# A change to a kernel

A Trainium2 kernel in raw Bass. Each change is traced through the code before it is run; then its result is given, and at the end why.

## The inputs

From the reference program:

~~~python
kernel_name = 'mk_hybrid_d2_jaxref_r8_38f5f3'
~~~

The reference program's inputs, by name, type and shape:

~~~text
L0_attn_a_x: float32 [4, 512, 128]
L0_attn_a_Q: float32 [64, 128, 16]
L0_attn_a_K: float32 [64, 128, 16]
L0_attn_a_V: float32 [64, 128, 16]
L0_attn_a_W: float32 [128, 64, 16]
L0_attn_b_gain: float32 []
L0_attn_b_w_q: float32 [128, 128]
L0_attn_b_w_k: float32 [128, 128]
L0_attn_b_w_v: float32 [128, 128]
L0_attn_b_w_o: float32 [128, 128]
L0_ffn_Wqkv: float32 [6, 128, 3072]
L0_ffn_q_scale: float32 [6, 64]
L0_ffn_k_scale: float32 [6, 64]
L0_ffn_Wo: float32 [6, 1024, 128]
L0_ffn_ln_g: float32 [6, 128]
L0_ffn_ln_b: float32 [6, 128]
L0_ffn_W1: float32 [6, 128, 682]
L0_ffn_b1: float32 [6, 682]
L0_ffn_W2: float32 [6, 341, 128]
L0_ffn_b2: float32 [6, 128]
L1_attn_a_w_qkv: float32 [128, 384]
L1_attn_a_w_out: float32 [128, 128]
L1_attn_a_b_out: float32 [128]
L1_attn_b_W: float32 [128, 128]
L1_attn_b_proj: float32 [128]
L1_attn_b_concat_w: float32 [128, 256]
L1_attn_b_concat_b: float32 [128]
L1_ffn_w_gate: float32 [16, 128]
L1_ffn_w1_e: float32 [16, 64, 128]
L1_ffn_w3_e: float32 [16, 64, 128]
L1_ffn_w2_e: float32 [16, 128, 64]
L1_ffn_w1_s: float32 [128, 128]
L1_ffn_w3_s: float32 [128, 128]
L1_ffn_w2_s: float32 [128, 128]
~~~

## The kernel

This version passes the check below. Parts that the changes do not touch are left out, as marked.

~~~python
from contextlib import ExitStack
import numpy as np
import concourse.bass as bass
from concourse import mybir
F32 = mybir.dt.float32
BF16 = mybir.dt.bfloat16
ALU = mybir.AluOpType
ACT = mybir.ActivationFunctionType
AX = mybir.AxisListType
P = 128
D = 128
B, S = 4, 512
TPB = S // P
NT = B * TPB
NEG = -1.0e30
LN_EPS = 1e-5
def wait(eng, sem, value):
    if isinstance(value, int) and value <= 0:
        return
    eng.wait_ge(sem, value)
def slot(t):
    return (t // TPB) * (TPB + 1) + t % TPB + 1
class Pool_:
    def __init__(self, nc, ctx, tag):
        self.nc, self.ctx, self.tag = nc, ctx, tag
    def sb(self, name, shape, dt=F32):
        return self.ctx.enter_context(self.nc.sbuf_tensor(f"{self.tag}_{name}", shape, dt))
    def ps(self, name, shape, dt=F32):
        return self.ctx.enter_context(self.nc.psum_tensor(f"{self.tag}_{name}", shape, dt))
    def sem(self, name):
        return self.ctx.enter_context(self.nc.semaphore(f"{self.tag}_{name}"))
def layernorm(nc, tag, src, dst):
    with ExitStack() as ctx:
        new = Pool_(nc, ctx, tag)
        stats = new.sb("stats", [P, NT, 6])
        mean_var = new.sb("mean_var", [P, NT, 2])
        log_var = new.sb("log_var", [P, NT])
        rstd = new.sb("rstd", [P, NT])
        stats_ready, moments_ready, eps_added, rstd_ready, centred, dve_chain = (
            new.sem(n) for n in ("stats", "moments", "eps_added", "rstd_ready", "centred", "chain"))
        block = ctx.enter_context(nc.Block())
        @block.vector
        def _(dve):
            for t in range(NT):
                dve.bn_stats(stats[:, t, :], src[:, slot(t), :]).then_inc(stats_ready, 1)
            for t in range(NT):
                dve.wait_ge(stats_ready, t + 1)
                dve.bn_aggr(mean_var[:, t, :], stats[:, t, :]).then_inc(moments_ready, 1)
            dve.wait_ge(moments_ready, NT)
            dve.tensor_scalar(log_var[:, :], mean_var[:, :, 1], LN_EPS, None, ALU.add).then_inc(eps_added, 1)
            dve.wait_ge(rstd_ready, 2)
            for t in range(NT):
                dve.tensor_scalar(dst[:, slot(t), :], src[:, slot(t), :], mean_var[:, t, 0:1],
                                  rstd[:, t:t + 1], ALU.subtract, ALU.mult).then_inc(centred, 1)
        @block.scalar
        def _(act):
            act.wait_ge(eps_added, 1)
# ... lines 58 to 63 stand in the diff
KEYS = WINDOW + P
WINDOWS = P // WINDOW
SEEN = 2 * WINDOW
PAIRS = HEADS // 2
FF_CHUNKS = [(0, 128), (128, 128), (256, FF - 256)]
def rotary_base():
# ... lines 70 to 74 left out
    base = ((half + np.float32(0.4 * DH)) / np.float32(1.4 * DH)).astype(np.float32)
    scale = (base[None, :] ** ((t - S // 2) / (WINDOW // 2))[:, None]).astype(np.float32)
    scale = np.concatenate([scale, scale], -1)
    cos, sin = np.cos(freqs), np.sin(freqs)
# ... lines 79 to 103 stand in the diff
    with ExitStack() as ctx:
        new = Pool_(nc, ctx, tag)
        w_qk = new.sb("w_qk", [P, 2, 2 * INNER])
        w_v = new.sb("w_v", [P, 2, INNER])
        w_o = new.sb("w_o", [P, PAIRS, D])
# ... lines 109 to 115 left out
        centre = new.sb("centre", [P, P])
# ... lines 117 to 121 left out
        R = new.sb("R", [P, B, S + 1])
# ... lines 123 to 140 left out
        rstd = new.sb("rstd", [P, S])
# ... lines 142 to 145 left out
        ps_s = new.ps("ps_s", [P, 1024])
        ps_m = [new.ps(f"ps_m{n}", [P, 512]) for n in range(2)]
# ... lines 148 to 156 stand in the diff
         o_ready, y_full, x1_ready) = (new.sem(n) for n in (
             "s_full", "max_ready", "diff_ready", "exp_ready", "sum_ready", "inv_ready", "p_ready", "pT_full",
             "pT_ready", "pv_done", "o_ready", "y_full", "x1_ready"))
        (cen_full, msq_ready, var_full, mlog_ready, rstd_ready, xg_ready, xn_ready, g_full, gelu_ready, u_full,
# ... lines 161 to 166 stand in the diff
                self.s, self.k, n = s, k, TPB * s + k
                self.i, self.a, self.o, self.w, self.p = n, n - 1, n - 2, n - 3, k % 2
                self.front, self.attend, self.out, self.add = (0 <= n - lag < STEPS for lag in range(4))
                self.m = s - 1 if k == 3 else s - 2
                self.mlp = 0 <= self.m < SUPER
                self.ws = s if k == 3 else s - 1
# ... lines 173 to 211 left out
                def copy(q, row, w, at, n):
                    for u in range(2):
                        sp.dma_start(values[SEEN * u + at:SEEN * u + at + n, p, w, :],
                                     v_rows[row:row + n, q, u, :]).then_inc(done, 16)
# ... lines 216 to 249 left out
        def _(pool):
# ... lines 251 to 315 left out
            def step(t):
# ... lines 317 to 326 left out
                if t.front:
# ... lines 328 to 330 left out
                    norm_qk(i, 1)
            pool.wait_ge(base_loaded, 48)
# ... lines 333 to 343 stand in the diff
                tab = table[:, s // B, k, 2 * g:2 * g + 2, :]
                cos = tab[:, 0, :].unsqueeze(1).to_broadcast([P, HEADS, DH])
                wait(dve, squared, 4 * i + 2 * g + 2)
                wait(dve, summed, 2 * i + g)
                dve.tensor_tensor(cos_part[:, :].rearrange("p (h e) -> p h e", e=DH),
                                  ps_f[:, :].rearrange("p (h e) -> p h e", e=DH), cos, ALU.mult)
# ... lines 350 to 369 left out
            def shifted_logits(a, pa):
                bank = ps_s[:, :].rearrange("p (c k) -> p c k", k=SEEN)
# ... lines 372 to 391 left out
            def step(t):
# ... lines 393 to 424 left out
                for e in exits(s, k):
                    at = slot(TPB * (e % B))
                    wait(dve, exit_full, e - SUPER + 5)
                    for n in range(2):
                        dims = slice(DH * n, DH * n + DH)
                        last = dve.tensor_tensor(
# ... lines 431 to 436 stand in the diff
        @block.scalar
        def _(act):
            def square(i, c):
                wait(act, proj_full, 4 * i + c + 1)
                wait(act, sumsq_ready, 2 * i + c // 2)
                act.activation(squares[:, c % 2, :], ps_f[:, 512 * (c % 2):512 * (c % 2) + 512],
                               ACT.Square).then_inc(squared, 1)
# ... lines 444 to 457 left out
            def step(t):
# ... lines 459 to 501 left out
                if t.front:
# ... lines 503 to 507 left out
                    act.activation(v_rows[:, p, :, :].rearrange("p u x -> p (u x)"), ps_f[:, :],
                                   ACT.Copy).then_inc(v_ready, 1)
                if t.attend:
                    wait(act, diff_ready, a + 1)
                    act.activation(probs[:, 1 - p, :, :], probs[:, 1 - p, :, :], ACT.Exp).then_inc(exp_ready, 1)
                if t.mlp and k == 0:
# ... lines 514 to 519 stand in the diff
        @block.tensor
        def _(pe):
            def project(s, k, c):
                i = TPB * s + k
                pe.matmul(ps_f[:, 512 * (c % 2):512 * (c % 2) + 512], R[:, s % B, P * k:P * k + P],
                          w_qk[:, s % 2, 512 * c:512 * c + 512], start=True, stop=True).then_inc(proj_full, 1)
# ... lines 526 to 533 left out
            def scores(a, j):
                pa, bank = j % 2, ps_s[:, :].rearrange("p (h x) -> p h x", h=2)
# ... lines 536 to 540 left out
                for c in range(PAIRS):
                    for w in range(WINDOWS):
                        q = slice(WINDOW * w, WINDOW * w + WINDOW)
                        for h in range(2):
                            rows = slice(DH * h, DH * h + DH)
                            at = P * pa + WINDOW * (w - 1)
# ... lines 547 to 576 left out
            def step(t):
# ... lines 578 to 662 left out
                for e in exits(s, k):
                    wait(pe, x_ready, B + e + 1)
                    wait(pe, v_ready, STEPS)
                    wait(pe, added, e - SUPER + 4)
                    for n in range(2):
                        for j in range(TPB):
# ... lines 669 to 679 stand in the diff
    with ExitStack() as ctx:
        new = Pool_(nc, ctx, tag)
        banks = [new.ps(f"bank{b}", [P, TPB, P]) for b in range(B)]
        turned, copied = new.sem("turned"), new.sem("copied")
        block = ctx.enter_context(nc.Block())
        @block.tensor
        def _(pe):
            for b in range(B):
                for j in range(TPB):
                    last = pe.transpose(banks[b][:, j, :], Y[:, slot(TPB * b + j), :], ident[:, :])
                last.then_inc(turned, 1)
        @block.vector
        def _(dve):
# ... lines 693 to 764 stand in the diff
        neg_max = new.sb("neg_max", [P, 2, 2])
        row_sum = new.sb("row_sum", [P, 2, 2])
# ... lines 767 to 769 left out
        oT = new.sb("oT", [P, S])
        ps_x = new.ps("ps_x", [P, 512])
# ... lines 772 to 781 stand in the diff
        block = ctx.enter_context(nc.Block())
        class Now:
            def __init__(self, i):
                self.i, self.a, self.o = i, i - 1, i - 2
                self.front = i < STEPS
                self.out = 2 <= i
            def has(self, slot):
# ... lines 789 to 795 left out
        def _(sp):
            def load(i, p):
                done = (w_loaded0, w_loaded1)[p]
                sp.dma_start(w_pair[:, p, :, :], dram["a_qkv"][i % PAIRS]).then_inc(done, 16)
            def load_out(i, p):
                done = (out_loaded0, out_loaded1)[p]
# ... lines 802 to 831 stand in the diff
                    wait(dve, s_full, 2 * u + h + 1)
                    wait(dve, exp_ready, 2 * (u - 2) + h + 1)
                    dve.tensor_reduce(neg_max[:, t % 2, h:h + 1], ps_s[t % 2][h][:, 0:cols(t)], AX.X, ALU.max,
                                      negate=True).then_inc(max_ready, 1)
            def normalize(a, t):
# ... lines 837 to 841 left out
                for h in range(2):
                    dve.tensor_scalar(probs[:, t % TPB, h, 0:cols(t)], probs[:, t % TPB, h, 0:cols(t)],
# ... lines 844 to 851 stand in the diff
                    if s.has(t - 1):
                        normalize(a, t - 1)
                    if s.front and t == 1:
                        wait(dve, k_full, i + 1)
                        wait(dve, s_full, 2 * TPB * (i - 1))
                        dve.tensor_copy(kT[:, p, :], ps_x[:, :]).then_inc(k_ready, 1)
                    if s.front and t == 2:
                        wait(dve, v_full, i + 1)
                        wait(dve, pv_done, TPB * (i - 1))
                        dve.tensor_copy(v[:, p, :, :], ps_x[:, :].rearrange("p (j e) -> p j e", e=P)).then_inc(v_ready, 1)
                    if s.out and t == 3:
                        wait(dve, z_full, o + 1)
                        tiles = X[:, 5 * (o // PAIRS) + 1:5 * (o // PAIRS) + 5, :]
                        wait(dve, x_added, o)
# ... lines 866 to 871 stand in the diff
            def exp(a, t):
                u = TPB * a + t
                for h in range(2):
# ... lines 875 to 877 left out
                    act.activation(probs[:, t, h, 0:cols(t)], ps_s[t % 2][h][:, 0:cols(t)], ACT.Exp,
# ... lines 879 to 887 left out
            def step(s, p):
                i, a, o = s.i, s.a, s.o
                for t in range(TPB):
# ... lines 891 to 894 left out
                    if s.front and t == 0:
                        wait(act, q_full, i + 1)
                        wait(act, s_full, 2 * TPB * (i - 1))
                        act.activation(qT[:, p, :], ps_x[:, :], ACT.Copy, scale=1.0 / P).then_inc(q_ready, 1)
                    if s.out and t == 2:
# ... lines 900 to 905 stand in the diff
            def scores(a, p, t):
                u = TPB * a + t
                if t == 0:
                    wait(pe, q_ready, a + 1)
                    wait(pe, k_ready, a + 1)
# ... lines 911 to 927 left out
            def weigh_values(a, p, t):
# ... lines 929 to 931 left out
                if k == 0:
                    wait(pe, o_ready, (a if t == 0 else a - 1))
                    wait(pe, v_ready, (a + 1 if t == 0 else a))
                for c in range(k + 1):
                    for h in range(2):
                        last = pe.matmul(ps_o[DH * h:DH * h + DH, P * k:P * k + P], v[:, p, c, DH * h:DH * h + DH],
                                         probsT[:, t % 2, h, P * c:P * c + P], start=(c == 0), stop=(c == k))
# ... lines 939 to 944 stand in the diff
                    if s.has(t - 2):
                        turn(a, t - 2)
                    if s.has(t - 3):
# ... lines 948 to 965 stand in the diff
                        wait(pe, (out_loaded0, out_loaded1)[p], 16 * (o // 2 + 1))
                        wait(pe, o_ready, o + 1)
                        wait(pe, v_ready, i + 1 if s.front else STEPS)
                        wait(pe, x_added, o)
                        for t_ in range(TPB):
# ... lines 971 to 977 stand in the diff
def block_diagonal(pool, tile_, size, done, inside, outside):
# ... lines 979 to 981 left out
    pool.affine_select(out=tile_, in_=tile_, compare_op=ALU.is_ge, fill=outside, base=0,
# ... lines 983 to 986 left out
def channel_attention(nc, tag, X, Y, ident, dram):
    GROUPS = TPB * 2 * HEADS
    MIX = 0.5 / np.sqrt(0.5)
    with ExitStack() as ctx:
        new = Pool_(nc, ctx, tag)
        YT = new.sb("YT", [P, NT, P])
# ... lines 993 to 1012 left out
        made = new.sem("made")
# ... lines 1014 to 1019 left out
        block = ctx.enter_context(nc.Block())
        SCALE = float(1.0 / np.sqrt(np.float32(S)))
        @block.gpsimd
        def _(pool):
            block_diagonal(pool, block_mask[:, :, :], HD_B, made, 0.0, NEG)
# ... lines 1025 to 1065 left out
        def _(act):
            for b in range(B):
                act.wait_ge(qkv_full, b + 1)
                for bank in range(2):
                    last = act.activation(sq[:, 512 * bank:512 * bank + 512],
                                          ps_qk[:, 2 * bank:2 * bank + 2, :, :].rearrange("p j w d -> p (j w d)"),
                                          ACT.Square)
                last.then_inc(squared, 1)
                act.wait_ge(summed, b + 1)
                act.activation(ss[:, :], ss[:, :], ACT.Sqrt).then_inc(rooted, 1)
                act.activation(vT[:, :], ps_v[:, :], ACT.Copy).then_inc(v_ready, 1)
                act.wait_ge(max_ready, b + 1)
                act.activation(probs[:, :], logits[:, :], ACT.Exp, bias=neg_max[:, 0:1],
                               accum_out=row_sum[:, 0:1]).then_inc(exp_ready, 1)
                act.wait_ge(o_full, b + 1)
                act.activation(oT[:, :], ps_o[:, :], ACT.Copy).then_inc(o_ready, 1)
# ... lines 1082 to 1106 left out
        new = Pool_(nc, ctx, tag)
# ... lines 1108 to 1112 left out
        (loaded, squared, summed, rooted, chain, scaled, turned) = (new.sem(n) for n in (
            "loaded", "squared", "summed", "rooted", "chain", "scaled", "turned"))
        block = ctx.enter_context(nc.Block())
        @block.sync
        def _(sp):
            sp.dma_start(w[:, :, :], dram["b_w"].rearrange("n o e -> o n e")).then_inc(loaded, 16)
            sp.dma_start(gain[:, :], dram["b_gain"].partition_broadcast(P)).then_inc(loaded, 16)
        @block.scalar
        def _(act):
            act.wait_ge(summed, 1)
            act.activation(norm[:, :], norm[:, :], ACT.Sqrt).then_inc(rooted, 1)
# ... lines 1124 to 1143 left out
        def _(pe):
            pe.wait_ge(scaled, 4)
            for n in range(4):
                last = pe.transpose(ps_w[:, n, :], w[:, n, :], ident[:, :])
            last.then_inc(turned, 1)
HALF_WIN, WIN = 32, 64
# ... lines 1150 to 1152 left out
def window_attention(nc, tag, X, Y, ident, identb, dram):
    SPAN = S + 2 * HALF_WIN
# ... lines 1155 to 1158 left out
    QUAD, WIDTH = 4, 2 * (DH_W + 1)
    HALF = HEADS // 2
    with ExitStack() as ctx:
        new = Pool_(nc, ctx, tag)
        padded = new.sb("padded", [P, B, SPAN])
# ... lines 1164 to 1182 left out
        oT = new.sb("oT", [P, P])
        ps_s = new.ps("ps_s", [P, QUAD, 512])
# ... lines 1185 to 1198 stand in the diff
            def __init__(self, n):
                self.a, self.o, self.w = n, n - 1, n - 2
                self.attend, self.out, self.add = n < NT, 0 <= n - 1 < NT, 0 <= n - 2 < NT
                self.b = n // TPB + 1
                self.q = n % TPB == 0 and self.b < B
                self.k = n % TPB == 1 and self.b < B
# ... lines 1205 to 1214 left out
        def _(sp):
            sp.dma_start(w_qkv[:, :, :].rearrange("p a d -> p (a d)"), dram["w_qkv"]).then_inc(w_loaded, 16)
            sp.dma_start(w_out[:, :], dram["w_out"]).then_inc(out_loaded, 16)
            sp.dma_start(bias[:, :], dram["w_bias"].partition_broadcast(P)).then_inc(out_loaded, 16)
        @block.gpsimd
        def _(pool):
# ... lines 1221 to 1266 left out
            def step(t):
# ... lines 1268 to 1288 left out
                if t.add:
                    wait(pool, out_loaded, 32)
                    pool.tensor_tensor(X[:, slot(w), :], X[:, slot(w), :], bias[:, :], ALU.add).then_inc(biased, 1)
            run(step)
        @block.vector
        def _(dve):
            for r in range(QUAD):
# ... lines 1296 to 1305 stand in the diff
            dve.memset(values[0:LOCAL, :, :, :, DH_W:DH_W + 1], 1.0).then_inc(placed, 1)
            dve.memset(values[LOCAL:KEYS_W, :, :, :, WIDTH - 1:WIDTH], 1.0).then_inc(placed, 1)
# ... lines 1308 to 1342 left out
        def _(act):
# ... lines 1344 to 1347 left out
            def copy_k(b):
                wait(act, k_full, b + 1)
                wait(act, s_full, 2 * TPB * (b - 1))
                act.activation(kT[:, b % 2, HALF_WIN:HALF_WIN + S], ps_p[:, :], ACT.Copy).then_inc(k_ready, 1)
            def copy_pT(o, h):
                wait(act, pT_full, 2 * o + h + 1)
                wait(act, pv_done, o - 1)
                act.activation(probsT[:, o % 2, HALF * h:HALF * h + HALF, :].rearrange("p h t -> p (h t)"),
                               ps_t[0:KEYS_W, :], ACT.Copy).then_inc(pT_ready, 1)
            def exp(a, h):
# ... lines 1358 to 1367 stand in the diff
            act.activation(vg[LOCAL:KEYS_W, :, :, :].rearrange("p b h e -> p (b h e)"), ps_o[LOCAL:KEYS_W, :],
                           ACT.Copy).then_inc(vg_ready, 1)
# ... lines 1370 to 1394 left out
        def _(pe):
# ... lines 1396 to 1408 left out
            def scores(a, h):
# ... lines 1410 to 1428 left out
                for m in range(QUAD):
                    for c in range(BLOCKS_W):
                        block_ = slice(HALF_WIN * c, HALF_WIN * c + HALF_WIN)
                        at = P * j + HALF_WIN * c
# ... lines 1433 to 1444 left out
            def weigh_values(o):
                for x in range(HEADS):
                    for c in range(BLOCKS_W):
                        block_ = slice(HALF_WIN * c, HALF_WIN * c + HALF_WIN)
                        last = pe.matmul(ps_o[block_, WIDTH * x:WIDTH * x + WIDTH], probsT[:, o % 2, x, block_],
# ... lines 1450 to 1461 stand in the diff
            for b in range(B):
                tokens = padded[:, b, HALF_WIN:HALF_WIN + S].rearrange("p (g x) -> p g x", x=WIN)[:, :, 0]
                last = pe.matmul(ps_o[LOCAL:KEYS_W, P * b:P * b + P], tokens, w_qkv[:, 2, :], start=True, stop=True,
                                 tile_position=(0, LOCAL))
            last.then_inc(vg_full, 1)
            pe.wait_ge(made, MADE)
            pe.wait_ge(quartered, QUAD)
# ... lines 1469 to 1511 left out
EXPERTS, EXPERT_FF, GROUPS, TOP_GROUPS, TOP_K = 16, 64, 4, 2, 4
PER_GROUP = EXPERTS // GROUPS
BLOCKS = EXPERTS + 2
WIDE = BLOCKS * EXPERT_FF
# ... lines 1516 to 1523 left out
        new = Pool_(nc, ctx, tag)
        YT = new.sb("YT", [P, NT, P])
# ... lines 1526 to 1544 left out
        normed = Normed(nc, new, X, Y, ident, [ps_t[0], ps_t[1], ps_out[1], ps_u[1]],
                        lambda b: [(YT[:, TPB * b:TPB * b + TPB, :].rearrange("p j t -> p (j t)"), slice(0, P))])
        (made, gate_full, scored, chain, combined) = (new.sem(n) for n in (
            "made", "gate_full", "scored", "chain", "combined"))
# ... lines 1549 to 1551 left out
        block = ctx.enter_context(nc.Block())
# ... lines 1553 to 1714 left out
        new = Pool_(nc, ctx, tag)
        YT = new.sb("YT", [P, NT, P])
# ... lines 1717 to 1737 left out
        block = ctx.enter_context(nc.Block())
        CHAIN = 11
        @block.sync
        def _(sp):
            sp.dma_start(w[:, :], dram["t_w"]).then_inc(loaded, 16)
            sp.dma_start(proj[:, :], dram["t_proj"].partition_broadcast(P)).then_inc(loaded, 16)
            sp.dma_start(w_cat[:, :, :], dram["t_cat"].rearrange("(a p) h -> p a h", p=P)).then_inc(loaded, 16)
            sp.dma_start(bias[:, :], dram["t_bias"].partition_broadcast(P)).then_inc(loaded, 16)
# ... lines 1746 to 1785 left out
        def _(act):
            for j in range(TPB):
                act.wait_ge(h_full, j + 1)
                act.activation(hp[:, :, :], ps_h[:, :, :], ACT.Tanh).then_inc(tanh_ready, 1)
                act.wait_ge(max_ready, j + 1)
                act.activation(prob[:, 0, 0:2], score[:, 0:2], ACT.Exp, bias=neg_max[:, 0:1],
                               accum_out=total[:, 0:1])
                act.activation(prob[:, 0, 2:3], score[:, 2:3], ACT.Copy, scale=0.0)
                act.activation(prob[:, 1, :], score[:, :], ACT.Exp, bias=neg_max[:, 1:2],
                               accum_out=total[:, 1:2]).then_inc(exp_ready, 1)
                act.wait_ge(biased, j + 1)
                act.activation(res[:, :, :], res[:, :, :], ACT.Tanh).then_inc(out_ready, 1)
# ... lines 1798 to 1816 left out
        new = Pool_(nc, ctx, "load")
        loaded, made = new.sem("loaded"), new.sem("made")
        block = ctx.enter_context(nc.Block())
        @block.sync
        def _(sp):
            for b in range(B):
                sp.dma_start(X[:, 5 * b + 1:5 * b + 5, :],
                             dram["x"][b].rearrange("(j p) d -> p j d", p=P)).then_inc(loaded, 16)
            sp.wait_ge(loaded, 16 * B)
            w_gate, w_g, w_u, w_d, weights_loaded = moe
            sp.dma_start(w_gate[:, :], dram["m_gate"]).then_inc(weights_loaded, 16)
            sp.dma_start(w_g[:, :], dram["m_g"]).then_inc(weights_loaded, 16)
            sp.dma_start(w_u[:, :], dram["m_u"]).then_inc(weights_loaded, 16)
            sp.dma_start(w_d[:, :, :], dram["m_d"].rearrange("(c p) d -> p c d", p=P)).then_inc(weights_loaded, 16)
        @block.gpsimd
        def _(pool):
            pool.memset(ident[:, :], 0.0).then_inc(made, 1)
            pool.wait_ge(made, 1)
            pool.affine_select(out=ident[:, :], in_=ident[:, :], compare_op=ALU.not_equal, fill=1.0, base=0,
                               pattern=[[-1, P]], channel_multiplier=1).then_inc(made, 1)
            pool.wait_ge(made, 2)
            pool.tensor_copy(identb[:, :], ident[:, :])
        @block.vector
        def _(dve):
            for b in range(B):
                dve.memset(X[:, 5 * b, :], 0.0)
# ... lines 1843 to 1845 left out
        block = ctx.enter_context(nc.Block())
        @block.sync
        def _(sp):
            for b in range(B):
                sp.dma_start(out[b].rearrange("(j p) d -> p j d", p=P),
                             X[:, 5 * b + 1:5 * b + 5, :]).then_inc(stored, 16)
            sp.wait_ge(stored, 16 * B)
# ... lines 1853 to 1881 left out
def build(nc, dram, out):
    with ExitStack() as ctx:
        new = Pool_(nc, ctx, "all")
        X = new.sb("X", [P, B * (TPB + 1), D])
        Y = new.sb("Y", [P, B * (TPB + 1), D])
        ident = new.sb("ident", [P, P])
        identb = new.sb("identb", [P, P], BF16)
        table = new.sb("table", [P, DEPTH, TPB, 4, DH])
        moe = (new.sb("m_gate", [P, EXPERTS]), new.sb("m_g", [P, WIDE]), new.sb("m_u", [P, WIDE]),
               new.sb("m_d", [P, CHUNKS * TURNS, D]), new.sem("m_loaded"))
        load_stream(nc, dram, X, ident, identb, moe)
        with ExitStack() as zero_ctx:
            block = zero_ctx.enter_context(nc.Block())
            @block.gpsimd
            def _(pool):
                for b in range(B):
# ... lines 1898 to 1910 stand in the diff
            elif stage == "window":
                window_attention(nc, stage, X, Y, ident, identb, dram)
            elif stage.startswith("moe"):
                experts(nc, stage, X, Y, ident, dram, moe)
            elif stage == "attn_t":
                time_attention(nc, stage, X, Y, ident, dram)
# ... lines 1917 to 1921 left out
        block = ctx.enter_context(nc.Block())
        @block.gpsimd
        def _(pool):
            pool.sem_clear(range(ids[0], ids[-1] + 1))
# ... lines 1926 to 1945 left out
    arrays, dram = {}, {}
# ... lines 1947 to 1949 left out
        dram[name] = nc.dram_tensor(f"in_{name}", v.shape, _mybir.dt.from_np(v.dtype), kind="ExternalInput").ap()
# ... lines 1951 to 1954 left out
~~~

## The check

Each version is built for the chip and then run in the instruction-level simulator with its race detector on. The run must end, and the outputs must be finite and agree with the reference within bounds. A version can fail by a data race, a semaphore race, a deadlock, NaN or inf, wrong values, a read of memory that it has not written, or a refusal by the build. The simulator fills memory that was never written with NaN and refuses most reads of bytes that still belong to an earlier tile.

## Change 1, to the kernel above

~~~diff
--- before.py
+++ after.py
@@ -58,6 +58,63 @@
             act.activation(rstd[:, :], log_var[:, :], ACT.Ln).then_inc(rstd_ready, 1)
             act.wait_ge(rstd_ready, 1)
             act.activation(rstd[:, :], rstd[:, :], ACT.Exp, scale=-0.5).then_inc(rstd_ready, 1)
+class Normed:
+    def __init__(self, nc, new, X, Y, ident, banks, outs, copied=None):
+        self.X, self.Y, self.ident, self.banks, self.outs = X, Y, ident, banks, outs
+        self.stats = new.sb("n_stats", [P, NT, 6])
+        self.mean_var = new.sb("n_mean_var", [P, NT, 2])
+        self.log_var = new.sb("n_log_var", [P, NT])
+        self.rstd = new.sb("n_rstd", [P, NT])
+        (self.measured, self.moments, self.eps_added, self.logged, self.rstd_ready, self.centred, self.turned,
+         own) = (new.sem(n) for n in ("n_measured", "n_moments", "n_eps_added", "n_logged", "n_rstd_ready",
+                                      "n_centred", "n_turned", "n_copied"))
+        self.copied = own if copied is None else copied
+    def vector(self, dve):
+        def measure(b):
+            for t in range(TPB * b, TPB * b + TPB):
+                dve.bn_stats(self.stats[:, t, :], self.X[:, slot(t), :]).then_inc(self.measured, 1)
+            for t in range(TPB * b, TPB * b + TPB):
+                dve.wait_ge(self.measured, t + 1)
+                dve.bn_aggr(self.mean_var[:, t, :], self.stats[:, t, :]).then_inc(self.moments, 1)
+            dve.wait_ge(self.moments, TPB * b + TPB)
+            tiles = slice(TPB * b, TPB * b + TPB)
+            dve.tensor_scalar(self.log_var[:, tiles], self.mean_var[:, tiles, 1], LN_EPS, None,
+                              ALU.add).then_inc(self.eps_added, 1)
+        def centre(b):
+            dve.wait_ge(self.rstd_ready, b + 1)
+            for t in range(TPB * b, TPB * b + TPB):
+                dve.tensor_scalar(self.Y[:, slot(t), :], self.X[:, slot(t), :], self.mean_var[:, t, 0:1],
+                                  self.rstd[:, t:t + 1], ALU.subtract, ALU.mult).then_inc(self.centred, 1)
+        measure(0)
+        for b in range(1, B):
+            measure(b)
+            centre(b - 1)
+        centre(B - 1)
+    def scalar(self, act):
+        def factors(b):
+            tiles = slice(TPB * b, TPB * b + TPB)
+            act.wait_ge(self.eps_added, b + 1)
+            act.activation(self.log_var[:, tiles], self.log_var[:, tiles], ACT.Ln).then_inc(self.logged, 1)
+            act.wait_ge(self.logged, b + 1)
+            act.activation(self.rstd[:, tiles], self.log_var[:, tiles], ACT.Exp, scale=-0.5).then_inc(self.rstd_ready, 1)
+        def copy(b):
+            act.wait_ge(self.turned, b + 1)
+            for dst, rows in self.outs(b):
+                last = act.activation(dst, self.banks[b][rows, :], ACT.Copy)
+            last.then_inc(self.copied, 1)
+        factors(0)
+        factors(1)
+        for b in range(2, B):
+            factors(b)
+            copy(b - 2)
+        copy(B - 2)
+        copy(B - 1)
+    def tensor(self, pe):
+        for b in range(B):
+            pe.wait_ge(self.centred, TPB * b + TPB)
+            for j in range(TPB):
+                last = pe.transpose(self.banks[b][:, P * j:P * j + P], self.Y[:, slot(TPB * b + j), :], self.ident[:, :])
+            last.then_inc(self.turned, 1)
 DEPTH, HEADS, DH, WINDOW = 6, 16, 64, 32
 INNER = HEADS * DH
 FF = int(D * 4 * 2 / 3)
@@ -79,25 +136,6 @@
     sin = np.concatenate([-sin[:, :DH // 2], sin[:, DH // 2:]], -1)
     tab = np.stack([cos * scale * 8.0, sin * scale * 8.0, cos / scale, sin / scale], 1)
     return np.ascontiguousarray(tab.reshape(TPB, P, 4, DH).transpose(1, 0, 2, 3)).astype(np.float32)
-def rotary_tables(nc, tag, table, dram):
-    with ExitStack() as ctx:
-        new = Pool_(nc, ctx, tag + "_rot")
-        base = new.sb("base", [P, TPB, 4, DH])
-        scales = new.sb("scales", [P, DEPTH, 4, DH])
-        loaded, built = new.sem("loaded"), new.sem("built")
-        block = ctx.enter_context(nc.Block())
-        @block.sync
-        def _(sp):
-            sp.dma_start(base[:, :, :, :], dram["rotary"]).then_inc(loaded, 16)
-            sp.dma_start(scales[:, :, :, :].rearrange("p l a e -> p (l a e)"),
-                         dram["qk_scales"].partition_broadcast(P)).then_inc(loaded, 16)
-        @block.vector
-        def _(dve):
-            dve.wait_ge(loaded, 32)
-            for l in range(DEPTH):
-                for j in range(TPB):
-                    dve.tensor_tensor(table[:, l, j, :, :], base[:, j, :, :], scales[:, l, :, :],
-                                      ALU.mult).then_inc(built, 1)
 def ffn_stack(nc, tag, X, Y, table, ident, identb, dram):
     SUPER = DEPTH * B
     STEPS = SUPER * TPB
@@ -148,9 +186,9 @@
         base_loaded, wqkv_loaded, wo_loaded, w12_loaded, spread0, spread1, const_ready = (
             new.sem(n) for n in ("base_loaded", "wqkv_loaded", "wo_loaded", "w12_loaded", "spread0", "spread1",
                                  "const_ready"))
-        (entered, x_ready, proj_full, squared, rotated, summed, sumsq_ready, clamped, logged,
+        (x_ready, proj_full, squared, rotated, summed, sumsq_ready, clamped, logged,
          rn_ready, qk_ready, qT_full, kT_full, qT_ready, kT_ready, v_full, v_ready) = (new.sem(n) for n in (
-             "entered", "x_ready", "proj_full", "squared", "rotated", "summed", "sumsq_ready",
+             "x_ready", "proj_full", "squared", "rotated", "summed", "sumsq_ready",
              "clamped", "logged", "rn_ready", "qk_ready", "qT_full", "kT_full", "qT_ready", "kT_ready", "v_full",
              "v_ready"))
         (s_full, max_ready, diff_ready, exp_ready, sum_ready, inv_ready, p_ready, pT_full, pT_ready, pv_done,
@@ -161,6 +199,8 @@
          hid_ready, down_full, exit_full, added) = (new.sem(n) for n in (
              "cen_full", "msq_ready", "var_full", "mlog_ready", "rstd_ready", "xg_ready", "xn_ready", "g_full",
              "gelu_ready", "u_full", "hid_ready", "down_full", "exit_full", "added"))
+        normed = Normed(nc, new, X, Y, ident, [ps_s[:, 0:512], ps_s[:, 512:1024], ps_m[0][:, :], ps_m[1][:, :]],
+                        lambda b: [(R[0:DH, b, 0:S], slice(0, DH)), (R[DH:P, b, 1:S + 1], slice(DH, P))], x_ready)
         block = ctx.enter_context(nc.Block())
         class Now:
             def __init__(self, s, k):
@@ -333,11 +373,6 @@
             run(step)
         @block.vector
         def _(dve):
-            for b in range(B):
-                wait(dve, entered, b + 1)
-                bank = (ps_s[:, 0:512], ps_s[:, 512:1024], ps_m[0][:, :], ps_m[1][:, :])[b]
-                dve.tensor_copy(R[0:DH, b, 0:S], bank[0:DH, :])
-                dve.tensor_copy(R[DH:P, b, 1:S + 1], bank[DH:P, :]).then_inc(x_ready, 1)
             def turn_pairs(s, k, g):
                 i = TPB * s + k
                 src = ps_f[:, :].rearrange("p (h a e) -> p h a e", a=2, e=DH // 2)
@@ -431,6 +466,7 @@
                             X[:, at:at + TPB, dims], X[:, at:at + TPB, dims],
                             ps_f[:, 512 * n:512 * n + 512].rearrange("p (j d) -> p j d", d=D)[:, :, dims], ALU.add)
                     last.then_inc(added, 1)
+            normed.vector(dve)
             dve.wait_ge(const_ready, CONSTS)
             dve.wait_ge(base_loaded, 48)
             run(step)
@@ -514,6 +550,7 @@
                     gelu(m, 0)
                     gelu(m, 1)
             act.preload_act_table_set("natural_log_exp_and_others")
+            normed.scalar(act)
             act.wait_ge(base_loaded, 48)
             act.wait_ge(const_ready, CONSTS)
             run(step)
@@ -669,11 +706,7 @@
                             at = 512 * n + P * j
                             last = pe.transpose(ps_f[:, at:at + P], R[:, e % B, P * j + n:P * j + n + P], ident[:, :])
                     last.then_inc(exit_full, 1)
-            for b in range(B):
-                bank = (ps_s[:, 0:512], ps_s[:, 512:1024], ps_m[0][:, :], ps_m[1][:, :])[b]
-                for j in range(TPB):
-                    last = pe.transpose(bank[:, P * j:P * j + P], Y[:, slot(TPB * b + j), :], ident[:, :])
-                last.then_inc(entered, 1)
+            normed.tensor(pe)
             pe.wait_ge(const_ready, CONSTS)
             run(step)
 def transpose_stream(nc, tag, Y, YT, ident):
@@ -693,72 +726,16 @@
             for b in range(B):
                 dve.wait_ge(turned, b + 1)
                 dve.tensor_copy(YT[:, TPB * b:TPB * b + TPB, :], banks[b][:, :, :]).then_inc(copied, 1)
-class Normed:
-    def __init__(self, nc, new, X, Y, ident, banks, outs):
-        self.X, self.Y, self.ident, self.banks, self.outs = X, Y, ident, banks, outs
-        self.stats = new.sb("n_stats", [P, NT, 6])
-        self.mean_var = new.sb("n_mean_var", [P, NT, 2])
-        self.log_var = new.sb("n_log_var", [P, NT])
-        self.rstd = new.sb("n_rstd", [P, NT])
-        (self.measured, self.moments, self.eps_added, self.logged, self.rstd_ready, self.centred, self.turned,
-         self.copied) = (new.sem(n) for n in ("n_measured", "n_moments", "n_eps_added", "n_logged", "n_rstd_ready",
-                                              "n_centred", "n_turned", "n_copied"))
-        self.copies = len(outs(0))
-    def vector(self, dve):
-        def measure(b):
-            for t in range(TPB * b, TPB * b + TPB):
-                dve.bn_stats(self.stats[:, t, :], self.X[:, slot(t), :]).then_inc(self.measured, 1)
-            for t in range(TPB * b, TPB * b + TPB):
-                dve.wait_ge(self.measured, t + 1)
-                dve.bn_aggr(self.mean_var[:, t, :], self.stats[:, t, :]).then_inc(self.moments, 1)
-            dve.wait_ge(self.moments, TPB * b + TPB)
-            tiles = slice(TPB * b, TPB * b + TPB)
-            dve.tensor_scalar(self.log_var[:, tiles], self.mean_var[:, tiles, 1], LN_EPS, None,
-                              ALU.add).then_inc(self.eps_added, 1)
-        def centre(b):
-            dve.wait_ge(self.rstd_ready, b + 1)
-            for t in range(TPB * b, TPB * b + TPB):
-                dve.tensor_scalar(self.Y[:, slot(t), :], self.X[:, slot(t), :], self.mean_var[:, t, 0:1],
-                                  self.rstd[:, t:t + 1], ALU.subtract, ALU.mult).then_inc(self.centred, 1)
-        measure(0)
-        for b in range(1, B):
-            measure(b)
-            centre(b - 1)
-        centre(B - 1)
-    def scalar(self, act):
-        def factors(b):
-            tiles = slice(TPB * b, TPB * b + TPB)
-            act.wait_ge(self.eps_added, b + 1)
-            act.activation(self.log_var[:, tiles], self.log_var[:, tiles], ACT.Ln).then_inc(self.logged, 1)
-            act.wait_ge(self.logged, b + 1)
-            act.activation(self.rstd[:, tiles], self.log_var[:, tiles], ACT.Exp, scale=-0.5).then_inc(self.rstd_ready, 1)
-        def copy(b):
-            act.wait_ge(self.turned, b + 1)
-            for dst, rows in self.outs(b):
-                act.activation(dst, self.banks[b][rows, :], ACT.Copy).then_inc(self.copied, 1)
-        factors(0)
-        factors(1)
-        for b in range(2, B):
-            factors(b)
-            copy(b - 2)
-        copy(B - 2)
-        copy(B - 1)
-    def tensor(self, pe):
-        for b in range(B):
-            pe.wait_ge(self.centred, TPB * b + TPB)
-            for j in range(TPB):
-                last = pe.transpose(self.banks[b][:, P * j:P * j + P], self.Y[:, slot(TPB * b + j), :], self.ident[:, :])
-            last.then_inc(self.turned, 1)
-def causal_attention(nc, tag, X, Y, ident, identb, dram):
+def causal_attention(nc, tag, X, Y, table, ident, identb, dram):
     STEPS = B * PAIRS
     with ExitStack() as ctx:
         new = Pool_(nc, ctx, tag)
         YT = new.sb("YT", [P, NT, P])
-        transpose_stream(nc, tag + "_turn", Y, YT, ident)
+        base = new.sb("base", [P, TPB, 4, DH])
+        scales = new.sb("scales", [P, DEPTH, 4, DH])
         w_pair = new.sb("w_pair", [P, 2, 3, P])
         w_out = new.sb("w_out", [P, 2, P])
         causal = new.sb("causal", [P, P], BF16)
-        tokens = new.sb("tokens", [P, 2, TPB, P])
         qT = new.sb("qT", [P, 2, S])
         kT = new.sb("kT", [P, 2, S])
         v = new.sb("v", [P, 2, TPB, P])
@@ -772,10 +749,12 @@
         ps_s = [[new.ps(f"ps_s{n}{h}", [P, 512]) for h in range(2)] for n in range(2)]
         ps_pT = [new.ps(f"ps_pT{h}", [P, 512]) for h in range(2)]
         ps_o = new.ps("ps_o", [P, 512])
-        w_loaded0, w_loaded1, out_loaded0, out_loaded1, made = (
-            new.sem(n) for n in ("w_loaded0", "w_loaded1", "out_loaded0", "out_loaded1", "made"))
-        (tok_ready, q_full, k_full, v_full, q_ready, k_ready, v_ready) = (new.sem(n) for n in (
-            "tok_ready", "q_full", "k_full", "v_full", "q_ready", "k_ready", "v_ready"))
+        normed = Normed(nc, new, X, Y, ident, [bank[:, :] for pair in ps_s for bank in pair],
+                        lambda b: [(YT[:, TPB * b:TPB * b + TPB, :].rearrange("p j t -> p (j t)"), slice(0, P))])
+        w_loaded0, w_loaded1, out_loaded0, out_loaded1, rot_loaded, made, built = (
+            new.sem(n) for n in ("w_loaded0", "w_loaded1", "out_loaded0", "out_loaded1", "rot_loaded", "made", "built"))
+        (q_full, k_full, v_full, q_ready, k_ready, v_ready) = (new.sem(n) for n in (
+            "q_full", "k_full", "v_full", "q_ready", "k_ready", "v_ready"))
         (s_full, max_ready, exp_ready, inv_ready, p_ready, pT_full, pT_ready, pv_done, o_ready, z_full,
          x_added) = (new.sem(n) for n in ("s_full", "max_ready", "exp_ready", "inv_ready", "p_ready", "pT_full",
                                           "pT_ready", "pv_done", "o_ready", "z_full", "x_added"))
@@ -802,30 +781,28 @@
                 sp.dma_start(w_out[:, p, :], dram["a_out"][i % PAIRS]).then_inc(done, 16)
             load(0, 0)
             load(1, 1)
-            load_out(0, 0)
-            load_out(1, 1)
-            with sp.Fori(1, STEPS // 2) as two_steps:
-                i = 2 * two_steps
-                sp.wait_ge(v_full, i - 1)
-                load(i, 0)
-                sp.wait_ge(v_full, i)
-                load(i + 1, 1)
-                sp.wait_ge(z_full, i - 1)
-                load_out(i, 0)
-                sp.wait_ge(z_full, i)
-                load_out(i + 1, 1)
+            sp.dma_start(base[:, :, :, :], dram["rotary"]).then_inc(rot_loaded, 16)
+            sp.dma_start(scales[:, :, :, :].rearrange("p l a e -> p (l a e)"),
+                         dram["qk_scales"].partition_broadcast(P)).then_inc(rot_loaded, 16)
+            for j in range(STEPS):
+                if j + 2 < STEPS:
+                    sp.wait_ge(v_full, j + 1)
+                    load(j + 2, j % 2)
+                wait(sp, z_full, j - 1)
+                load_out(j, j % 2)
         @block.gpsimd
         def _(pool):
             pool.memset(causal[:, :], 0.0).then_inc(made, 1)
             pool.wait_ge(made, 1)
             pool.affine_select(out=causal[:, :], in_=causal[:, :], compare_op=ALU.is_ge, fill=NEG, base=0,
                                pattern=[[-1, P]], channel_multiplier=1).then_inc(made, 1)
+            pool.wait_ge(rot_loaded, 32)
+            for l in range(DEPTH):
+                for j in range(TPB):
+                    pool.tensor_tensor(table[:, l, j, :, :], base[:, j, :, :], scales[:, l, :, :],
+                                       ALU.mult).then_inc(built, 1)
         @block.vector
         def _(dve):
-            def copy_tokens(i, p):
-                wait(dve, v_full, i - 1)
-                at = TPB * (i // PAIRS)
-                dve.tensor_copy(tokens[:, p, :, :], YT[:, at:at + TPB, :]).then_inc(tok_ready, 1)
             def row_max(a, t):
                 u = TPB * a + t
                 for h in range(2):
@@ -844,8 +821,6 @@
                                       inv_sum[:, t % 2, h:h + 1], None, ALU.mult).then_inc(p_ready, 1)
             def step(s, p):
                 i, a, o = s.i, s.a, s.o
-                if s.front:
-                    copy_tokens(i, p)
                 for t in range(TPB):
                     if s.has(t):
                         row_max(a, t)
@@ -866,6 +841,7 @@
                         dve.scalar_tensor_tensor(out=tiles, in0=ps_x[:, :].rearrange("p (j e) -> p j e", e=P),
                                                  scalar=1.0 / HEADS, in1=tiles,
                                                  op0=ALU.mult, op1=ALU.add).then_inc(x_added, 1)
+            normed.vector(dve)
             run(step)
         @block.scalar
         def _(act):
@@ -900,6 +876,7 @@
                         wait(act, pv_done, TPB * o + TPB)
                         wait(act, z_full, o)
                         act.activation(oT[:, :], ps_o[:, :], ACT.Copy).then_inc(o_ready, 1)
+            normed.scalar(act)
             run(step)
         @block.tensor
         def _(pe):
@@ -939,6 +916,8 @@
                 last.then_inc(pv_done, 1)
             def step(s, p):
                 i, a, o = s.i, s.a, s.o
+                at = TPB * (min(i, STEPS - 1) // PAIRS)
+                tokens = YT[:, at:at + TPB, :]
                 for t in range(TPB):
                     if s.has(t):
                         scores(a, 1 - p, t)
@@ -948,18 +927,18 @@
                         weigh_values(a, 1 - p if t == 3 else p, t - 3)
                     if s.front and t == 0:
                         wait(pe, (w_loaded0, w_loaded1)[p], 16 * (i // 2 + 1))
-                        wait(pe, tok_ready, i + 1)
+                        wait(pe, v_ready, i)
                         wait(pe, x_added, i - 2)
-                        pe.matmul(ps_x[:, :], w_pair[:, p, 0, :], tokens[:, p, :, :], start=True,
+                        pe.matmul(ps_x[:, :], w_pair[:, p, 0, :], tokens, start=True,
                                   stop=True).then_inc(q_full, 1)
                     if s.front and t == 1:
                         wait(pe, q_ready, i + 1)
-                        pe.matmul(ps_x[:, :], w_pair[:, p, 1, :], tokens[:, p, :, :], start=True,
+                        pe.matmul(ps_x[:, :], w_pair[:, p, 1, :], tokens, start=True,
                                   stop=True).then_inc(k_full, 1)
                     if s.front and t == 2:
                         wait(pe, k_ready, i + 1)
                         for j in range(TPB):
-                            last = pe.matmul(ps_x[:, P * j:P * j + P], tokens[:, p, j, :], w_pair[:, p, 2, :],
+                            last = pe.matmul(ps_x[:, P * j:P * j + P], YT[:, at + j, :], w_pair[:, p, 2, :],
                                              start=True, stop=True)
                         last.then_inc(v_full, 1)
                     if s.out and t == 3:
@@ -971,7 +950,9 @@
                             last = pe.matmul(ps_x[:, P * t_:P * t_ + P], oT[:, P * t_:P * t_ + P], w_out[:, p, :],
                                              start=True, stop=True)
                         last.then_inc(z_full, 1)
+            normed.tensor(pe)
             pe.wait_ge(made, 2)
+            pe.wait_ge(normed.copied, B)
             run(step)
 HD_B = D // HEADS
 MP_EPS = 1e-4
@@ -1185,14 +1166,16 @@
         ps_t = new.ps("ps_t", [P, 1024])
         ps_p = new.ps("ps_p", [P, 512])
         ps_o = new.ps("ps_o", [P, 512])
-        w_loaded, out_loaded, made, quartered, padding, placed, turned, entered, vg_full, vg_ready = (new.sem(n) for n in (
-            "w_loaded", "out_loaded", "made", "quartered", "padding", "placed", "turned", "entered", "vg_full", "vg_ready"))
+        w_loaded, out_loaded, made, quartered, padding, placed, vg_full, vg_ready = (new.sem(n) for n in (
+            "w_loaded", "out_loaded", "made", "quartered", "padding", "placed", "vg_full", "vg_ready"))
         (q_full, k_full, q_ready, k_ready, kg_ready, quad_ready, v_full, v_ready, vg_placed) = (new.sem(n) for n in (
             "q_full", "k_full", "q_ready", "k_ready", "kg_ready", "quad_ready", "v_full", "v_ready", "vg_placed"))
         (s_full, max_ready, diff_ready, exp_ready, pT_full, pT_ready, pv_done, inv_ready, parts_ready, summed,
          oT_full, oT_ready, out_full, biased, x_added) = (new.sem(n) for n in (
              "s_full", "max_ready", "diff_ready", "exp_ready", "pT_full", "pT_ready", "pv_done", "inv_ready",
              "parts_ready", "summed", "oT_full", "oT_ready", "out_full", "biased", "x_added"))
+        normed = Normed(nc, new, X, Y, ident, [ps_s[:, b, :] for b in range(B)],
+                        lambda b: [(padded[:, b, HALF_WIN:HALF_WIN + S], slice(0, P))])
         block = ctx.enter_context(nc.Block())
         MADE = 20
         class Now:
@@ -1296,10 +1279,7 @@
                 rows = slice(HALF_WIN * r, HALF_WIN * r + HALF_WIN)
                 dve.tensor_copy(quarter[rows, :, :], identb[rows, rows].unsqueeze(1).to_broadcast(
                     [HALF_WIN, BLOCKS_W, HALF_WIN])).then_inc(quartered, 1)
-            dve.wait_ge(padding, 2)
-            for b in (0, 2):
-                dve.wait_ge(turned, b + 1)
-                dve.tensor_copy(padded[:, b, HALF_WIN:HALF_WIN + S], ps_s[:, b, :]).then_inc(entered, 1)
+            normed.vector(dve)
             for p in range(2):
                 dve.memset(values[:, p, :, :, :], 0.0).then_inc(placed, 1)
             dve.wait_ge(placed, 2)
@@ -1358,10 +1338,7 @@
                 wait(act, diff_ready, 2 * a + h + 1)
                 x = probs[:, a % 2, HALF * h:HALF * h + HALF, :].rearrange("p h x -> p (h x)")
                 act.activation(x, x, ACT.Exp).then_inc(exp_ready, 1)
-            act.wait_ge(padding, 2)
-            for b in (1, 3):
-                act.wait_ge(turned, b + 1)
-                act.activation(padded[:, b, HALF_WIN:HALF_WIN + S], ps_s[:, b, :], ACT.Copy).then_inc(entered, 1)
+            normed.scalar(act)
             copy_q(0)
             copy_k(0)
             act.wait_ge(vg_full, 1)
@@ -1450,12 +1427,10 @@
                                          values[:, o % 2, c, x, :], start=True, stop=True,
                                          tile_position=(0, HALF_WIN * c))
                 last.then_inc(pv_done, 1)
-            for b in range(B):
-                for j in range(TPB):
-                    last = pe.transpose(ps_s[:, b, P * j:P * j + P], Y[:, slot(TPB * b + j), :], ident[:, :])
-                last.then_inc(turned, 1)
+            normed.tensor(pe)
             pe.wait_ge(w_loaded, 16)
-            pe.wait_ge(entered, B)
+            pe.wait_ge(padding, 2)
+            pe.wait_ge(normed.copied, B)
             project_q(0)
             pe.wait_ge(q_ready, 1)
             project_k(0)
@@ -1898,13 +1873,11 @@
                     pool.memset(Y[:, 5 * b, :], 0.0)
         for stage in STAGES:
             clear_semaphores(nc)
-            if not stage.startswith("moe"):
+            if stage in ("attn_b", "attn_t"):
                 layernorm(nc, stage + "_norm", X, Y)
             if stage == "attn_a":
-                causal_attention(nc, stage, X, Y, ident, identb, dram)
+                causal_attention(nc, stage, X, Y, table, ident, identb, dram)
             elif stage.startswith("ffn"):
-                if stage == "ffn0":
-                    rotary_tables(nc, stage, table, dram)
                 ffn_stack(nc, stage, X, Y, table, ident, identb, dram)
             elif stage == "attn_b":
                 channel_attention(nc, stage, X, Y, ident, dram)
~~~

### Trace

1. The hunks, in order.
   - `Normed` moves above the FFN, takes an optional `copied` semaphore, loses `self.copies`, and now increments once per batch, on the last copy.
   - `rotary_tables` is deleted.
   - `ffn_stack`: `entered` goes and a `Normed` is built on `ps_s` (2 banks), `ps_m[0]` and `ps_m[1]`, writing `R` and signalling `x_ready`. The DVE copies and PE transposes are replaced.
   - `causal_attention`: `transpose_stream` and `tokens` go. `base`, `scales`, `rot_loaded`, `built` and a `Normed` on the four `ps_s` banks arrive. The SP loop is unrolled, Pool builds `table`, and PE reads `YT` directly.
   - `window_attention`: `turned` and `entered` go. A `Normed` on `ps_s[:, b, :]` writes `padded`, and the `padding` wait moves to PE.
   - `build`: `layernorm` runs only for `attn_b` and `attn_t`.

2. `Normed`, batch 0. DVE runs four `bn_stats` (`measured` 1..4), and each `bn_aggr` waits for its own count. `tensor_scalar` waits `moments` 4 and makes `eps_added` 1. ACT takes Ln after 1, waits `logged` 1, takes Exp, and makes `rstd_ready` 1. DVE runs `measure(1)` before `centre(0)`, which waits 1.
   Could `centre(0)` and ACT's `copy` block each other? ACT runs `factors(0)`, `factors(1)`, `factors(2)`, `copy(0)`. `factors(2)` needs `measure(2)`, which follows `centre(0)` on DVE, which needs only `factors(0)`. At the end, `factors(3)` needs `measure(3)`, after `centre(1)`, and `centre(3)` needs `rstd_ready` 4. PE waits `centred` 4, 8, 12, 16. There is no cycle.

3. The single increment: `last.then_inc(self.copied, 1)`. In the FFN, `copy(b)` makes two ACT copies, into `R[0:DH, b, 0:S]` and `R[DH:P, b, 1:S+1]`, and only the second signals. Does it cover the first? The Trainium skill's PSUM page gives ScalarE a strict FIFO queue, and the increment sits on an engine instruction. Shapes are [64, 512] on both sides, starting at partitions 0 and 64. In the other uses `outs` has one entry, so counts are 1 per batch either way. The experts' printed call also has one entry. Its later lines are left out, so any use of `copies` there cannot be seen.

4. `x_ready` changes its incrementing engine for the first four counts, from DVE to ACT. Later counts pass 4, as `wait(pe, x_ready, B + e + 1)` shows. Could a later increment meet a wait for 2, 3 or 4? A residual update of batch 0 must follow its projections, and `square` on ACT consumes those. `normed.scalar(act)` stands wholly before `run(step)`, so ACT's squares and later work follow all four increments. The later update depends on that work, so ACT's four increments come first. The incrementing line of the later updates is left out, but the dependence through `squared` holds whichever engine it is.

5. FFN PSUM reuse. PE transposes into bank b while ACT may read bank b-1. `ps_s` is [128, 1024] fp32, 4096 bytes, two banks, and the halves at 0 and 512 are one each. Before the first scores overwrite `ps_s`, Q and K must pass through `squared`, which ACT produces after its last copy. `ps_m` serves later work, behind the same ACT order. Each transpose is start-fresh fp32, and none accumulates. X is read by DVE in `centre` and written by DVE only in `exits`, far later. `preload_act_table_set` precedes Ln, Exp and Copy. `ident` and Y are already live. New space is 384+128+64+64 = 640 bytes, small.

6. `table` now comes from Pool in `attn_a`. Its inputs are loaded by two DMAs on `rot_loaded`, and `pool.wait_ge(rot_loaded, 32)` asks for the full sum, so both have landed. All operands are fp32 SBUF, so Pool is allowed. Output slices `table[:, l, j]` are disjoint. `built` has no waiter, as before, and the block ends between stages. The reader is `ffn_stack`. The order of `STAGES` is left out; that `attn_a` precedes the first FFN is assumed from naming, not shown.

7. SP in `attn_a`, with STEPS = 32 and PAIRS = 8.
   - j=0: wait `v_full` 1, load pair 2 into slot 0, no z wait, output weights 0.
   - j=1: `v_full` 2, pair 3 in slot 1, output weights 1.
   - j=15: `v_full` 16, pair 17 in slot 1, `z_full` 14, weights 15 in slot 1, last used by z of 13. Count 14 means z of 0..13 is done.
   - j=31: no pair, `z_full` 30, weights 31.

   Does SP block PE? At iteration j, PE can reach V of step j: pair j was issued at j-2, and the output phase of step j-1 needs weights j-3, already issued. `z_full` j-1 is z of j-2, made in step j at t=3, needing weights j-2, also issued. For each parity a load is issued only after PE consumed the previous one, so two loads never overlap on one semaphore.

8. `tok_ready` is replaced by `wait(pe, v_ready, i)`. The shared bank is `ps_x`. At step i, t=0, Q overwrites it. The previous readers are DVE's V copy of step i-1 and DVE's residual add in step i-1, which has o = i-3. `v_ready` i covers V copies of 0..i-1. `wait(pe, x_added, i - 2)` covers adds 0..i-3. At i=0 both are skipped; at i=3 they are 3 and 1, and at i=31 they are 31 and 29. K waits `q_ready`, V waits `k_ready`, and z waits `v_ready` i+1. The old DVE wait on `v_full` protected only `tokens`, which is gone.

9. `YT` as an operand: `at = TPB * (min(i, STEPS - 1) // PAIRS)` gives 0 for i = 0..7, 4 at 8, and 12 at 31; the drain steps 32 and 33 also give 12 but are not front. `YT[:, at:at + TPB, :]` is [128, 4, 128], as `tokens` was. The writer is ACT, and `pe.wait_ge(normed.copied, B)` precedes `run(step)`. The same wait frees the `ps_s` banks for scores. The PSUM count is 1 + 4 + 2 + 1 = 8 banks. In SBUF, `base` 4096 and `scales` 6144 arrive and `tokens` 4096 leaves.

10. Window. ACT alone now writes the centre of `padded`, without first waiting `padding` 2. Does a padding memset cover the centre? The writers of `padding` are left out. If they touch only the two 32-column borders, there is no overlap, and the reader is guarded by `pe.wait_ge(padding, 2)` and `pe.wait_ge(normed.copied, B)`. `copy_k(0)` on ACT waits `k_full`, which PE produces after both waits. This point remains unprinted, but two increments fit two borders.

11. Window PSUM: four `ps_s[:, b, :]` banks of 512 fp32, all copied before PE goes on. DVE makes its `quarter` copies first and then runs `normed.vector` with no dependence on later PE work, so no cycle. `vg` reads `padded` after both waits.

12. Removing `layernorm` for `attn_a`, FFN and window leaves each with its own normalisation by the same formula. No printed fault remains. The riskiest new access is Q's overwrite of `ps_x` without `tok_ready`, closed by `wait(pe, v_ready, i)` with `x_added`. Residual doubt lies in the unprinted `padding` memsets and `STAGES`. The forecast is a pass.

Verdict before the run: it passes the check (chance of passing: 85 in 100).

### Result

The version passed the check. It also gave the right result on a Trainium2 chip.

## Why change 1 passed

A near version failed with a data race:

~~~text
PsumBankConflict: PSUM bank conflict (core 0): DVE READ(attn_a_ps_x) and the earlier PE WRITE(attn_a_ps_x) both use PSUM bank 0, partitions 0-31, and nothing orders them: the earlier instruction is PE instruction #27 and engine DVE is only synchronized with PE instructions through #22.
Prior Instruction I-4208 :  PE Matmult wait:S[attn_a_w_loaded1]>=16 out=[dt.float32@attn_a_ps_x_set:[[512, 128], [1, 512]]] in=[dt.float32@attn_a_YT_set:[[2048, 128], [1, 512]], dt.float32@attn_a_w_pair_set+384:[[768, 128], [1, 128]]] start_tensor_calc=True stop_tensor_calc=True tile_size=(128, 128) tile_position=(0, 0)  update:S[attn_a_q_full]++1
[cut]
~~~

From that version to this one:

~~~diff
--- before.py
+++ after.py
@@ -928,4 +928,5 @@
                     if s.front and t == 0:
                         wait(pe, (w_loaded0, w_loaded1)[p], 16 * (i // 2 + 1))
+                        wait(pe, v_ready, i)
                         wait(pe, x_added, i - 2)
                         pe.matmul(ps_x[:, :], w_pair[:, p, 0, :], tokens, start=True,
~~~

The easiest place to break was `ps_x`, one bank shared by Q, K, V and z. The passing kernel's PE waited `tok_ready` at `i + 1`. `copy_tokens(i, p)` stood on DVE's queue behind the V copy of the previous step, so that wait also ordered the V read before the next Q write. This change removes `copy_tokens` and PE reads `YT` directly; `wait(pe, v_ready, i)` restores the order by naming the V copy itself.

The near version lacks only that line. Its message names a PE write into `attn_a_ps_x` from `attn_a_YT_set` and `w_pair_set+384` with `q_full` incremented: Q of step 1, slot 1. DVE was synchronized through PE instruction #22. Sixteen transposes, one Q, one K and four V matmuls make 22, so the DVE read is likely the V copy of step 0, which waits `v_full`. `wait(pe, x_added, i - 2)` is skipped at i = 1, so nothing held Q back until that copy had ended; the wait on `w_loaded1` in the message orders only the weights.

The rule comes from the message, and the Trainium skill's PSUM page agrees: two engines must not use one bank and quadrant at once. That the near version would harm a chip is not run.

The trace in hindsight. The forecast was right. Step 8 decided it: it listed the V copy as a reader of `ps_x` and closed the overwrite with `v_ready` i, covering V copies 0..i-1, and `x_added` i-2, covering adds 0..i-3. Recounted: 32 steps, 8 PSUM banks, 640 bytes of new `Normed` space, and 4096, 6144 and 4096 bytes for `base`, `scales` and `tokens`.

Step 3 inferred from a FIFO queue that the last copy's increment covers the first. The PSUM page does not spell out ScalarE completion order; the run found no race there. Step 6 rested on the unprinted `STAGES`, and step 10 on the unprinted `padding` writers. The pass and the right chip result settle both for this version.

To carry over. When a staging copy is removed along with its semaphore, check what else that wait ordered through the copying engine's queue, above all earlier reads of a PSUM bank that the waiting engine will overwrite, and name those reads with their own semaphore.
